# A change to a kernel

A Trainium2 kernel in raw Bass. Each change is traced through the code before it is run; then its result is given, and at the end why.

## The inputs

From the reference program:

~~~python
kernel_name = 'mk_xattn_ffn_d1_seqx_r4_5a819e'
~~~

The reference program's inputs, by name, type and shape:

~~~text
x: float32 [128, 128, 256]
ctx_1024: float32 [128, 128, 256]
L0_xattn_Wq: float32 [256, 256]
L0_xattn_bq: float32 [256]
L0_xattn_Wk: float32 [256, 256]
L0_xattn_bk: float32 [256]
L0_xattn_Wv: float32 [256, 256]
L0_xattn_bv: float32 [256]
L0_xattn_rel_emb: float32 [16, 249]
L0_ffn_gate_w: float32 [16, 256]
L0_ffn_Wg: float32 [16, 512, 256]
L0_ffn_Wu: float32 [16, 512, 256]
L0_ffn_Wd: float32 [16, 256, 512]
L0_ffn_Ws_g: float32 [512, 256]
L0_ffn_Ws_u: float32 [512, 256]
L0_ffn_Ws_d: float32 [256, 512]
~~~

## The kernel

This version passes the check below. Parts that the changes do not touch are left out, as marked.

~~~python
import concourse.bass as bass
from concourse import mybir
from contextlib import ExitStack
B, S, D = 128, 128, 256
H = 16
DK = D // H
E = 16
F = 512
CAP = S * 2 // E
P = 128
DC = D // P
FC = F // P
# ... lines 13 to 15 left out
LW = 32
SCALE = -float(DK) ** -0.5
EPS = 1e-5
LOWEST = -3.0e38
MAXLEN = 125
RELS = 2 * S - 1
# ... lines 22 to 29 left out
def wait(eng, sem, n):
    if not (isinstance(n, int) and n <= 0):
        eng.wait_ge(sem, n)
def count(eng, n):
    if not isinstance(n, int):
        eng.compute_val(n)
    return n
def at_least(b, n):
    return not isinstance(b, int) or b >= n
def below(b, n):
    return not isinstance(b, int) or b < n
# ... lines 41 to 53 stand in the diff
    with ExitStack() as ctx:
        def sb(name, shape, dt=fp32):
# ... lines 56 to 68 stand in the diff
        parity = sb("parity", [P, 2])
# ... lines 70 to 85 stand in the diff
        pT = [sb(f"pT{s}", [P, G, GH, S]) for s in range(2)]
        oT = [sb(f"oT{s}", [P, G, P]) for s in range(2)]
        rinv = [sb(f"rinv{s}", [P, H]) for s in range(2)]
        att = [sb(f"att{s}", [P, D]) for s in range(2)]
        x1 = sh.x1
        st2 = [sb(f"st2{s}", [P, 6]) for s in range(2)]
        mv2 = [sb(f"mv2{s}", [P, 2]) for s in range(2)]
# ... lines 93 to 98 stand in the diff
        o_ps = sh.low[:, 1, :].rearrange("p (g t) -> p g t", t=P)
# ... lines 100 to 106 stand in the diff
        bv_ld = sem("bv_ld")
        rel_ld = [sem(f"rel_ld{g}") for g in range(G)]
        par0 = sem("par0")
# ... lines 110 to 117 stand in the diff
        eps1 = sem("eps1")
        rstd1 = sem("rstd1")
# ... lines 120 to 127 stand in the diff
        max_done = [sem(f"max_done{g}") for g in range(G)]
        exp_done = [sem(f"exp_done{g}") for g in range(G)]
# ... lines 130 to 138 left out
        stats2 = sem("stats2")
        eps2 = sem("eps2")
        rstd2 = sem("rstd2")
        x2_done = sem("x2_done")
        x2t_done = sem("x2t_done")
        x2T_done = sem("x2T_done")
        lgp_done = sem("lgp_done")
        lg_done = sem("lg_done")
# ... lines 147 to 173 stand in the diff
                sp.wait_ge(x1_done, b + 1)
                sp.dma_start(x1_d[b], x1[s % 2][:, :]).then_inc(x1_st[s % 2], 16)
                sp.wait_ge(x2_done, b + 1)
                sp.dma_start(xn_d[b], x2[s % 2][:, :]).then_inc(x2_st[s % 2], 16)
            def store_rows_T(b, s):
                sp.wait_ge(x2T_done, b + 1)
                sp.dma_start(xT_d[:, b], x2T[s % 4][:, :, :]).then_inc(x2T_st[s % 4], 16)
            def store_logits(b):
# ... lines 182 to 193 stand in the diff
                    for n in range(2):
                        for k in range(4):
                            sp.wait_ge(x2T_st[k], 16 * (n + 1))
# ... lines 197 to 202 stand in the diff
                if isinstance(b, int) and b == B:
                    for k in range(4):
                        sp.wait_ge(x2T_st[k], 16 * 3)
                    sp.wait_ge(x1_st[0], 16 * 2)
                    sp.wait_ge(x1_st[1], 16 * 2)
                    steps.load_residual(0, 0)
                if isinstance(b, int) and b == B + 1:
                    steps.load_tokens(2, 0)
                if live(b - 2):
# ... lines 212 to 218 stand in the diff
        def gpsimd(pool):
            pool.memset(ident[:, :], 0.0).then_inc(sh.ident0, 1)
            pool.memset(parity[:, :], 0.0).then_inc(par0, 1)
            pool.memset(scale[:, :], SCALE).then_inc(par0, 1)
            pool.memset(ppow[:, :], -0.5).then_inc(par0, 1)
            pool.memset(epsc[:, :], EPS).then_inc(par0, 1)
            pool.wait_ge(sh.ident0, 1)
            pool.affine_select(out=ident[:, :], in_=ident[:, :], compare_op=ALU.not_equal, fill=1.0,
                               base=0, pattern=[[-1, P]], channel_multiplier=1).then_inc(sh.ident_made, 1)
# ... lines 228 to 249 stand in the diff
                    pool.wait_ge(x1_st[s % 2], 16 * (rounds(b, s, 2) - 1))
                pool.tensor_tensor(x1[s % 2][:, :], att[s % 2][:, :], xb[s % 4][:, :], ALU.add).then_inc(x1_done, 1)
            def second_norm(b, s):
                ready, used, stored = count(pool, b + 1), count(pool, b - 1), count(pool, 16 * (rounds(b, s, 2) - 1))
                pool.wait_ge(bv_ld, 16)
                pool.wait_ge(rstd2, ready)
                wait(pool, x2t_done, used)
                wait(pool, x2_st[s % 2], stored)
                pool.tensor_scalar(x2[s % 2][:, :], x1[s % 2][:, :], mv2[s % 2][:, 0:1], rs2[s % 2][:, 0:1],
                                   ALU.subtract, ALU.mult).then_inc(x2_done, 1)
# ... lines 260 to 274 stand in the diff
            def raise_clock():
                for n in range(10):
# ... lines 277 to 322 stand in the diff
                if g < 2:
                    wait(pe, pT_done[g + 2], b)
                elif g == 2:
                    if below(b, B - 1):
# ... lines 327 to 333 stand in the diff
                        pe.wait_ge(att_done, b)
                    else:
                        pe.wait_ge(pT_done[1], 1)
                for j in range(GH):
                    last = pe.transpose(ring[g % 2][:, j, :], pr[s % 2][:, g, j, :], ident[:, :])
                last.then_inc(pt_done[g], 1)
            def project_v(b, s):
# ... lines 341 to 350 stand in the diff
                wait(pe, oT_done, b)
                for g in range(G):
                    pe.wait_ge(pT_done[g], b + 1)
                    for j in range(GH):
                        last = pe.matmul(o_ps[32 * j:32 * j + 32, g, :], v1[s % 2][:, head_of(g, j), :],
                                         pT[s % 2][:, g, j, :], start=True, stop=True)
                last.then_inc(av_done, 1)
            def outputs_back(b, s):
                pe.wait_ge(oT_done, b + 1)
                if below(b, B - 1):
# ... lines 361 to 363 left out
                for g in range(G):
                    last = pe.transpose(ring[1][:, g, :], oT[s % 2][:, g, :], ident[:, :])
                last.then_inc(o2_done, 1)
            def logits(b):
                pe.wait_ge(x2T_done, b + 1)
                pe.wait_ge(pT_done[0], b + 4 if below(b, B - 3) else B)
                if not below(b, B - 3):
# ... lines 371 to 373 left out
                for c in range(DC):
                    for j in range(4):
                        last = pe.matmul(lg_ps[LW * j:LW * j + LW, :], gate_s[:, c, :], x2T[j][:, c, :],
                                         start=c == 0, stop=c == DC - 1)
                last.then_inc(lgp_done, 1)
            def body(b, s):
                if isinstance(b, int) and b == B - 1:
# ... lines 381 to 388 stand in the diff
                    transposes(b + 2, s + 2)
                if live(b):
                    probs_T(b, s, 0)
                if live(b - 1):
                    weigh_values(b - 1, s - 1)
# ... lines 394 to 403 stand in the diff
                if live(b - 2) and below(b, B + 1):
                    rows_T(b - 2, s - 2)
                if live(b):
                    probs_T(b, s, 3)
                    probs_T(b, s, 2)
# ... lines 409 to 437 left out
                pe.wait_ge(att_done, B)
# ... lines 439 to 453 stand in the diff
                wait(act, av_done, b - 1)
                act.activation(v1[s % 2][:, :, 0:DK], v_ps.rearrange("p (h d) -> p h d", d=DK),
                               ACT.Copy).then_inc(v1_done, 1)
            def logits_out(b):
                act.wait_ge(lgp_done, b // 4 + 1 if isinstance(b, int) else (b - 3) // 4 + 1)
                act.wait_ge(v_done, b + 5 if below(b, B - 4) else B)
                if at_least(b, 4):
                    act.wait_ge(lg_st, 16 * (b // 4 if isinstance(b, int) else (b - 3) // 4))
                act.activation(lg[:, :], lg_ps, ACT.Copy).then_inc(lg_done, 1)
            def rows(b, s):
# ... lines 464 to 466 left out
                if at_least(b, 4):
                    act.wait_ge(x2T_st[s % 4], 16 * (rounds(b, s, 4) - 1))
                act.activation(x2T[s % 4][:, :, :], front[:, DC:2 * DC, :], ACT.Copy).then_inc(x2T_done, 1)
            def exps(b, s, g):
                wait(act, pt_done[g], b - 1)
                for j in range(GH):
                    act.wait_ge(max_done[g], GH * b + j + 1)
                    act.activation(pr[s % 2][:, g, j, :], sc[s % 2][:, g, j, :], ACT.Exp,
                                   bias=nmax[s % 2][:, g, j:j + 1], scale=-1.0).then_inc(exp_done[g], 1)
            def probs_out(b, s, g):
                act.wait_ge(pt_done[g], b + 1)
                wait(act, av_done, b - 1)
                act.activation(pT[s % 2][:, g, :, :], ring[0][:, :, :], ACT.Copy).then_inc(pT_done[g], 1)
            def outputs(b, s):
# ... lines 481 to 486 stand in the diff
            def body(b, s):
                if isinstance(b, int) and b == B - 1:
                    return last_batches()
                if isinstance(b, int) and b >= B:
                    return
                if live(b):
                    exps(b, s, 1)
                if live(b + 2):
                    front_T(b + 2, s + 2)
                if isinstance(b, int) and -2 <= b < 0:
                    negate_bias(2 * b + 4)
                    negate_bias(2 * b + 5)
                if live(b):
                    exps(b, s, 2)
                    probs_out(b, s, 0)
                if live(b - 1):
# ... lines 503 to 511 stand in the diff
                if live(b - 2):
                    rows(b - 2, s - 2)
                if live(b):
                    probs_out(b, s, 2)
                if isinstance(b, int) and b == B - 3:
                    steps.tokens_hi(0, 0)
            def last_batches():
# ... lines 519 to 524 left out
                rows(b - 2, s - 2)
# ... lines 526 to 533 left out
                rows(b - 1, s - 1)
# ... lines 535 to 540 left out
                rows(b, s)
# ... lines 542 to 545 left out
                steps.hidden_hi(1, 1, 2)
# ... lines 547 to 552 stand in the diff
                dve.bn_stats(st[s % 2][:, :], src[:, :]).then_inc(var, 1)
                ready = count(dve, b + 1)
                dve.wait_ge(v1_made, 5)
# ... lines 556 to 579 stand in the diff
                dve.wait_ge(s_done, ready)
                wait(dve, exp_done[g], used)
                for j in range(GH):
                    dve.tensor_tensor_reduce(out=sc[s % 2][:, g, j, :], in0=s_ps[g][:, j, :], in1=nbias[:, g, j, :],
                                             scale=1.0, scalar=-LOWEST, op0=ALU.add, op1=ALU.min,
# ... lines 585 to 589 left out
            def normalise(b, s):
# ... lines 591 to 594 left out
                dve.tensor_tensor(att[s % 2][:, :].rearrange("p (h d) -> p h d", d=DK), o_heads[:, :, 0:DK],
                                  rinv[s % 2][:, :].rearrange("p (h o) -> p h o", o=1).to_broadcast([P, H, DK]),
                                  ALU.mult).then_inc(att_done, 1)
            def stats_out(b, s):
                dve.wait_ge(x1_done, b + 1)
                wait(dve, x2_done, b - 1)
                stats(x1[s % 2], b, s, st2, mv2, var2, stats2)
            def parities():
                dve.wait_ge(sh.ident_made, 1)
                dve.wait_ge(par0, 4)
                blocks = ident[:, :].rearrange("p (a j d) -> p j a d", j=2, d=DK)
                for j in range(2):
                    dve.tensor_reduce(parity[:, j:j + 1], blocks[:, j, :, :], AX.XY, ALU.add).then_inc(const_dve, 1)
            def constants():
                dve.wait_ge(bqk_ld, 16 * 2)
                dve.wait_ge(const_dve, 2)
                dve.tensor_scalar(bq_neg[:, :], bq_s[:, :], SCALE, None, ALU.mult).then_inc(const_dve, 1)
                for j in range(2):
                    last = dve.tensor_scalar(bk_par[:, j, :], bk_s[:, :], parity[:, j:j + 1], None, ALU.mult)
                last.then_inc(const_dve, 1)
            def shared_weight_parts(k):
                dve.wait_ge(sh.loaded[k], 16)
                dve.tensor_copy(sh.hi[k][1][:, :], sh.raw[k][:, :]).then_inc(sh.hi_done, 1)
                dve.wait_ge(sh.hi_done, k + 1)
                dve.tensor_tensor(sh.lo[k][1][:, :], sh.raw[k][:, :], sh.hi[k][1][:, :].bitcast(fp32),
                                  ALU.subtract).then_inc(sh.lo_done, 1)
            dve.memset(gate_s[:, :, E:LW], 0.0).then_inc(v1_made, 1)
            for s in range(2):
                dve.memset(v1[s][:, :, DK + 1:VW], 0.0).then_inc(v1_made, 1)
                dve.memset(v1[s][:, :, DK:DK + 1], 1.0).then_inc(v1_made, 1)
            def body(b, s):
                if isinstance(b, int) and b == B - 1:
                    return last_batches()
                if isinstance(b, int) and b >= B:
                    return
                if live(b + 1):
                    add_bias_and_max(b + 1, s + 1, 0)
                    add_bias_and_max(b + 1, s + 1, 1)
                if live(b):
                    probs_out(b, s, 1)
                if live(b + 1):
                    add_bias_and_max(b + 1, s + 1, 2)
# ... lines 637 to 653 stand in the diff
                    stats_out(b - 1, s - 1)
                if isinstance(b, int) and 3 <= b < 6:
                    shared_weight_parts(b - 3)
# ... lines 657 to 682 left out
            batches(dve, body)
# ... lines 684 to 687 left out
def ffn_phase(nc, ctx, sem, sh, xT_d, x1_d, xn_rows, lg_d, w_src, out):
    Q = 4
    R = CAP // Q
    N = R * P
    SH = B // Q
# ... lines 693 to 695 left out
    def sb(name, shape, dt=fp32):
        return ctx.enter_context(nc.sbuf_tensor(name, shape, dt))
# ... lines 698 to 704 left out
    res = [sb(f"res{s}", [P, Q, D]) for s in range(2)]
    logit = sb("r_logit", [P, E, S])
    ex = sb("r_exp", [P, E, S])
    score = sb("r_score", [P, E, S])
    rest = sb("r_rest", [P, E, S])
    top = sb("r_max", [P, S])
    tot = sb("r_sum", [P, S])
    inv = sb("r_inv", [P, S])
# ... lines 713 to 721 left out
    yo = [sb(f"yo{s}", [P, Q, D]) for s in range(2)]
# ... lines 723 to 730 left out
    x_ld = sh.x_ld
# ... lines 732 to 769 left out
    def rounds(n, s):
        return n // 2 + 1 if isinstance(n, int) else (n - s) // 2 + 1
    def sync(sp):
        def load_tokens(n, s):
            wait(sp, xlo_done, n - 1)
            sp.dma_start(inp[s][:, :, :].rearrange("p b (c t) -> p b c t", c=DC), xT_d[:, bass.ds(n * Q, Q)]
                         ).then_inc(x_ld[s], 16)
# ... lines 777 to 783 left out
        def load_weight(e, k):
            sp.wait_ge(sh.lo_done, 3 * e + k + 1)
            sp.dma_start(sh.raw[k][:, :].rearrange("p (c n) -> p c n", c=DC if k < 2 else FC),
                         w_src[k][e].rearrange("(c p) n -> p c n", p=P)).then_inc(sh.loaded[k], 16)
# ... lines 788 to 814 left out
    def gpsimd(pool):
        pool.wait_ge(step, 1)
        pool.iota(first_row[:, :], pattern=[[0, 1]], base=0, channel_multiplier=S).then_inc(rows_made, 1)
# ... lines 818 to 823 left out
        def gather(n, e, es, q):
            ready, used = count(pool, e + 1), count(pool, n - SH - 1)
            pool.wait_ge(gidx_done, 1)
            if q == 0:
                pool.wait_ge(idx_done, ready)
            wait(pool, xt_done, used)
# ... lines 830 to 834 left out
        def scatter(n, e, es, q):
            ready = count(pool, n - SH + 1)
# ... lines 837 to 861 left out
        def body(n, e, es, q):
            if q == 1 and below(e, E - 1):
                indices(e + 1, 1 - es)
            if q < Q - 2:
                gather(n + 2, e, es, q + 2)
            elif below(e, E - 1):
                gather(n + 2, e + 1, 1 - es, q + 2 - Q)
            if q > 0:
                scatter(n - 1, e, es, q - 1)
            elif at_least(e, 1):
                scatter(n - 1, e - 1, 1 - es, Q - 1)
# ... lines 873 to 877 left out
    def tensor(pe):
        def slots_T(n, q):
# ... lines 880 to 882 left out
            for r in range(R):
                for c in range(DC):
                    last = pe.transpose(x_ps[:, c, r * P:(r + 1) * P], inp[q % 2][:, r, c * P:(c + 1) * P],
                                        ident[:, :])
            last.then_inc(xt_done, 1)
        def up(n, s, ws, f, weights_in):
# ... lines 889 to 892 left out
            for k, bank in ((0, g_ps[f % 2]), (1, u_ps[f % 2])):
                if f == 0 and weights_in is not None:
                    pe.wait_ge(sh.lo_done, weights_in + k + 1)
                parts = [(w, x, c) for c in range(DC)
                         for w, x in ((sh.hi, xhi), (sh.hi, xlo), (sh.lo, xhi))]
                for m, (w, x, c) in enumerate(parts):
                    last = pe.matmul(bank[:, :], w[k][ws][:, c * F + f * P:c * F + (f + 1) * P],
                                     x[s][:, c, :], start=m == 0, stop=m == len(parts) - 1)
            last.then_inc(gu_done, 1)
        def down(n, s, ws, weights_in, shared):
# ... lines 903 to 910 left out
            for r in range(Q):
                last = rows(y_ps[:, r, :], s, ws, r)
            last.then_inc(y_done, 1)
        def rows(acc, s, ws, r):
            parts = [(h, w, f) for f in range(FC)
                     for h, w in ((hhi, sh.hi), (hhi, sh.lo), (hlo, sh.hi))]
            for m, (h, w, f) in enumerate(parts):
                last = pe.matmul(acc, h[s][:, f, r * P:(r + 1) * P], w[2][ws][:, f * D:(f + 1) * D],
# ... lines 919 to 972 left out
    def scalar(act):
# ... lines 974 to 982 left out
        def out_half(n, e, es, q):
# ... lines 984 to 989 left out
            for r in range(R // 2):
                last = act.activation(yo[q % 2][:, r, :], y_ps[:, r, :], ACT.Copy,
                                      scale=w_e[es][:, q * R + r:q * R + r + 1])
# ... lines 993 to 1058 left out
    def vector(dve):
# ... lines 1060 to 1075 left out
        def choose(e0):
            done = 5 * e0
            pair = (e0, e0 + 1)
# ... lines 1079 to 1141 left out
        def hidden_lo(n, s, f):
# ... lines 1143 to 1145 left out
            dve.tensor_tensor(hlo[s][:, f, :], hid[f % 2], hhi[s][:, f, :].bitcast(fp32),
                              ALU.subtract).then_inc(hlo_done, 1)
        def finish(n, s):
            dve.wait_ge(y_done, n + 1)
            dve.wait_ge(r_ld[s], 16 * rounds(n, s))
            if at_least(n, 2):
                dve.wait_ge(o_st[s], 16 * (rounds(n, s) - 1))
            dve.tensor_tensor(yo[s][:, :, :], y_ps[:, :, :], res[s][:, :, :], ALU.add).then_inc(o_done, 1)
        def out_half(n, e, es, q):
            dve.wait_ge(y_done, n + 1)
            if at_least(n, SH + 2):
                dve.wait_ge(y_st[q % 2], 16 * R * (rounds(n - SH, q % 2) - 1))
# ... lines 1158 to 1160 left out
            for r in range(R // 2, R):
                last = dve.tensor_scalar(yo[q % 2][:, r, :], y_ps[:, r, :], w_e[es][:, q * R + r:q * R + r + 1],
                                         None, ALU.mult)
            last.then_inc(yb_done, 1)
        def late_row(n, r):
# ... lines 1166 to 1168 left out
            dve.wait_ge(y_st[q], 16 * R * (rounds(n - SH, q) - 1))
            k = (n - SH) % Q * R + r
            dve.tensor_scalar(yo[q][:, r, :], late_rows[r], w_e[1][:, k:k + 1], None, ALU.mult).then_inc(row_out[1], 1)
# ... lines 1172 to 1237 left out
class Shared:
    def __init__(self, nc, ctx, sem):
        def sb(name, shape, dt=fp32):
            return ctx.enter_context(nc.sbuf_tensor(name, shape, dt))
# ... lines 1242 to 1246 left out
        self.raw = [sb(f"w_raw{k}", [P, DC * F]) for k in range(3)]
        self.hi = [[sb(f"whi{k}{s}", [P, DC * F], f32r) for s in range(2)] for k in range(3)]
        self.lo = [[sb(f"wlo{k}{s}", [P, DC * F], f32r) for s in range(2)] for k in range(3)]
        self.loaded = [sem(f"w_loaded{k}") for k in range(3)]
        self.hi_done = sem("w_hi_done")
        self.lo_done = sem("w_lo_done")
        self.x1 = [sb(f"x1{s}", [P, D]) for s in range(2)]
        self.x2 = [sb(f"x2{s}", [P, D]) for s in range(2)]
        self.x2T = [sb(f"x2T{s}", [P, DC, P]) for s in range(4)]
        self.lg = sb("lg", [P, S])
# ... lines 1257 to 1260 left out
        self.inp = [sb(f"inp{s}", [P, 4, D]) for s in range(2)]
        self.xhi = [sb(f"xhi{s}", [P, DC, 4 * P], f32r) for s in range(2)]
        self.xlo = [sb(f"xlo{s}", [P, DC, 4 * P], f32r) for s in range(2)]
        self.x_ld = [sem(f"f_x_ld{s}") for s in range(2)]
# ... lines 1265 to 1267 left out
        self.low = ctx.enter_context(nc.psum_tensor("low", [P, DC, 4 * P], fp32))
        self.high = ctx.enter_context(nc.psum_tensor("high", [P, 4, D], fp32))
def program(nc, x, ctx_in, wq, bq, wk, bk, wv, bv, rel, gate, wg, wu, wd, sg, su, sd, out):
    x1_d = nc.dram_tensor("x1_rows", [B, S, D], fp32).ap()
    xn_d = nc.dram_tensor("normed_rows", [B, S, D], fp32).ap()
    xT_d = nc.dram_tensor("normed_rows_transposed", [P, B, DC, S], fp32).ap()
    lg_d = nc.dram_tensor("router_logits", [B // 4, 4 * LW, S], fp32).ap()
    with ExitStack() as ctx:
        def sem(name):
            return ctx.enter_context(nc.semaphore(name))
        sh = Shared(nc, ctx, sem)
        att = attention_phase(nc, sem, sh, x, ctx_in, wq, wk, wv, bq, bk, bv, rel, gate, x1_d, xn_d, xT_d, lg_d,
# ... lines 1280 to 1306 left out
_INS = ["x", "ctx_1024", "L0_xattn_Wq", "L0_xattn_bq", "L0_xattn_Wk", "L0_xattn_bk", "L0_xattn_Wv", "L0_xattn_bv",
        "L0_xattn_rel_emb", "L0_ffn_gate_w", "L0_ffn_Wg", "L0_ffn_Wu", "L0_ffn_Wd", "L0_ffn_Ws_g", "L0_ffn_Ws_u",
        "L0_ffn_Ws_d"]
def kernel(**inputs):
    import numpy as np
    import concourse.bacc as bacc
    from concourse.bass_utils import run_bass_kernel_spmd as run
    laid = {n: np.ascontiguousarray(inputs[n]) for n in _INS}
    for n in [_INS[1]] + _INS[9:]:
        laid[n] = np.ascontiguousarray(np.swapaxes(laid[n], -1, -2))
    rel = laid["L0_xattn_rel_emb"]
    n_rel = rel.shape[1]
    at = [j + n_rel if j < 0 else min(j, n_rel - 1) for j in range(MAXLEN - S, MAXLEN - S + RELS)]
    for n in ("L0_xattn_Wq", "L0_xattn_Wk"):
        laid[n] = np.ascontiguousarray(laid[n].reshape(D, G, DC, 2 * DK).transpose(0, 2, 1, 3).reshape(D, D))
# ... lines 1322 to 1328 stand in the diff
    out = nc.dram_tensor("out_0", (B, S, D), fp32, kind="ExternalOutput").ap()
    program(nc, *args, out)
    r = run(nc, [{f"in_{n}": laid[n] for n in _INS}], core_ids=[0])
    return r.results[0]["out_0"]
~~~

## The check

Each version is built for the chip and then run in the instruction-level simulator with its race detector on. The run must end, and the outputs must be finite and agree with the reference within bounds. A version can fail by a data race, a semaphore race, a deadlock, NaN or inf, wrong values, a read of memory that it has not written, or a refusal by the build. The simulator fills memory that was never written with NaN and refuses most reads of bytes that still belong to an earlier tile.

## Change 1, to the kernel above

~~~diff
--- before.py
+++ after.py
@@ -41,13 +41,13 @@
 def live(b):
     return not isinstance(b, int) or 0 <= b < B
 def batches(eng, body):
-    for b in range(-5, 8):
-        body(b, b % 4)
-    with eng.Fori(2, B // 4 - 2) as i:
-        for s in range(4):
-            body(4 * i + s, s)
+    for b in range(-7, 8):
+        body(b, b % 8)
+    with eng.Fori(1, B // 8 - 1) as i:
+        for s in range(8):
+            body(8 * i + s, s)
     for b in range(B - 8, B + 3):
-        body(b, b % 4)
+        body(b, b % 8)
 class Steps:
     pass
 def attention_phase(nc, sem, sh, x, ctx_in, wq, wk, wv, bq, bk, bv, rel, gate, x1_d, xn_d, xT_d, lg_d, shared_w):
@@ -56,13 +56,11 @@
             return ctx.enter_context(nc.sbuf_tensor(name, shape, dt))
         ident, nbias, gate_s = sh.ident, sh.nbias, sh.gate_s
         sc0 = sb("sc0", [P, G, GH, S])
-        xt = [sb(f"xt{s}", [P, D]) for s in range(4)]
-        ct = [sb(f"ct{s}", [P, DC, S]) for s in range(4)]
+        xt = [sb(f"xt{s}", [P, D]) for s in range(8)]
         pr0 = sb("pr0", [P, G, GH, S])
         sc = [sc0, sb("sc1", [P, G, GH, S])]
+        ct = [sb(f"ct{k}", [P, DC, 2, S]) for k in range(2)]
         wq_s = sb("wq_s", [P, DC, D])
-        wk_s = sb("wk_s", [P, DC, D])
-        wv_s = sb("wv_s", [P, DC, D])
         bq_s = sb("bq_s", [P, DC])
         bk_s = sb("bk_s", [P, DC])
         bv_all = sb("bv_all", [P, D])
@@ -70,16 +68,16 @@
         bq_neg = sb("bq_neg", [P, DC])
         bk_par = sb("bk_par", [P, 2, DC])
         scale = sb("scale", [P, 1])
-        ppow = sb("ppow", [P, 1])
-        epsc = sb("epsc", [P, 1])
+        ppow = sb("ppow", [P, 2])
+        epsc = sb("epsc", [P, 2])
         warm = sb("warm", [P, 1])
         xb = [sb(f"xb{s}", [P, D]) for s in range(4)]
         xn = [sb(f"xn{s}", [P, D]) for s in range(2)]
         st1 = [sb(f"st1{s}", [P, 6]) for s in range(2)]
-        mv1 = [sb(f"mv1{s}", [P, 2]) for s in range(2)]
-        rs1 = [sb(f"rs1{s}", [P, 2]) for s in range(2)]
+        mv1 = [sb(f"mv1{k}", [P, 2, 2]) for k in range(2)]
+        rs1 = [sb(f"rs1{k}", [P, 2, 2]) for k in range(2)]
         xT = [sb(f"xT{s}", [P, DC, P]) for s in range(2)]
-        qk = [sb(f"qk{s}", [P, DC, 3, P]) for s in range(2)]
+        qk = [sb(f"qk{k}", [P, 2, DC, 3, P]) for k in range(2)]
         v1 = [sb(f"v1{s}", [P, H, VW]) for s in range(2)]
         nmax = [sb(f"nmax{s}", [P, G, GH]) for s in range(2)]
         pr = [pr0, sb("pr1", [P, G, GH, S])]
@@ -93,6 +91,15 @@
         rs2 = [sb(f"rs2{s}", [P, 2]) for s in range(2)]
         x2 = sh.x2
         x2T, lg = sh.x2T, sh.lg
+        def pairs_of(tile):
+            return [tile[:, k * 2 * D:(k + 1) * 2 * D].rearrange("p (c b t) -> p c b t", c=DC, b=2) for k in range(2)]
+        def halves_of(tile):
+            return [tile[:, k * 2 * D:(k + 1) * 2 * D].rearrange("p (c n) -> p c n", c=DC) for k in range(2)]
+        c_hi = pairs_of(sh.hi[0][0]) + pairs_of(sh.hi[1][0])
+        c_lo = pairs_of(sh.lo[0][0]) + pairs_of(sh.lo[1][0])
+        wk_in, wv_in = halves_of(sh.raw[2])
+        wk_hi, wv_hi = halves_of(sh.hi[2][0])
+        wk_lo, wv_lo = halves_of(sh.lo[2][0])
         s_ps = [bank[:, :].rearrange("p (j t) -> p j t", t=S) for bank in sh.banks]
         ring = [sh.high[:, 2 * k:2 * k + 2, :].rearrange("p a (c t) -> p (a c) t", t=P) for k in range(2)]
         front = sh.low[:, 0, :].rearrange("p (a t) -> p a t", t=P)
@@ -100,7 +107,8 @@
         v_ps = sh.high[:, 0, :]
         lg_ps = ring[0][:, DC, :]
         o_heads = sh.high[:, 2:4, :].rearrange("p a (h d) -> p (a h) d", d=VW)
-        wqk_ld = sem("wqk_ld")
+        wq_ld = sem("wq_ld")
+        wk_ld = sem("wk_ld")
         bqk_ld = sem("bqk_ld")
         wv_ld = sem("wv_ld")
         gate_ld = sem("gate_ld")
@@ -110,8 +118,12 @@
         v1_made = sem("v1_made")
         const_dve = sem("const_dve")
         nbias_done = sem("nbias_done")
-        x_ld = [sem(f"x_ld{s}") for s in range(4)]
-        c_ld = [sem(f"c_ld{s}") for s in range(4)]
+        x_ld = [sem(f"x_ld{s}") for s in range(8)]
+        c_ld = [sem(f"c_ld{k}") for k in range(2)]
+        chi_done = sem("chi_done")
+        clo_done = sem("clo_done")
+        whi_done = sem("kv_hi_done")
+        wlo_done = sem("kv_lo_done")
         xb_done = sem("xb_done")
         var1 = sem("var1")
         stats1 = sem("stats1")
@@ -120,8 +132,11 @@
         xn_done = sem("xn_done")
         t_done = sem("t_done")
         xT_done = sem("xT_done")
-        qk_done = sem("qk_done")
-        qkT_done = sem("qkT_done")
+        q_done = sem("q_done")
+        qT_done = sem("qT_done")
+        k_done = sem("k_done")
+        ke_done = sem("ke_done")
+        ko_done = sem("ko_done")
         v_done = sem("v_done")
         v1_done = sem("v1_done")
         s_done = sem("s_done")
@@ -147,27 +162,30 @@
         x1_st, x2_st, x2T_st, lg_st = sh.x1_st, sh.x2_st, sh.x2T_st, sh.lg_st
         def rounds(b, s, of):
             return b // of + 1 if isinstance(b, int) else (b - s % of) // of + 1
+        def pair(b, s):
+            return (b - s % 2) // 2
+        def part_slots(b, s, m, j):
+            return qk[s // 2 % 2][:, :, m, j, :]
         def sync(sp, steps):
             def load_x(b, s):
-                wait(sp, xn_done, b - 3)
-                wait(sp, xb_done, b - 3)
-                sp.dma_start(xt[s % 4][:, :], x[b]).then_inc(x_ld[s % 4], 16)
+                wait(sp, xn_done, b - 7)
+                wait(sp, xb_done, b - 7)
+                sp.dma_start(xt[s % 8][:, :], x[b]).then_inc(x_ld[s % 8], 16)
             def load_ctx(b, s):
-                wait(sp, v_done, b - 3)
-                sp.dma_start(ct[s % 4][:, :, :], ctx_in[b].rearrange("(c p) t -> p c t", p=P)
-                             ).then_inc(c_ld[s % 4], 16)
+                wait(sp, clo_done, pair(b - 2, s))
+                sp.dma_start(ct[s // 2 % 2][:, :, :, :],
+                             ctx_in[pair(b, s)]).then_inc(c_ld[s // 2 % 2], 16)
             def load_bias(g):
                 sp.dma_start(nbias[:, g, :, :], bass.AP(rel.tensor, g * GH * RELS, [[1, P], [RELS, GH], [1, S]])
                              ).then_inc(rel_ld[g], 16)
             def load_constants(b):
-                if b == -4:
+                if b == -6:
                     load_bias(0)
                     sp.dma_start(bv_all[:, :], bass.AP(bv.tensor, 0, [[0, P], [1, D]])).then_inc(bv_ld, 16)
+                elif b == -4:
+                    load_bias(1)
+                    load_bias(2)
                 elif b == -3:
-                    load_bias(1)
-                    sp.dma_start(wv_s[:, :, :], wv.rearrange("(c p) n -> p c n", p=P)).then_inc(wv_ld, 16)
-                    load_bias(2)
-                elif b == -2:
                     load_bias(3)
                     sp.dma_start(gate_s[:, :, 0:E], gate.rearrange("(c p) n -> p c n", p=P)).then_inc(gate_ld, 16)
             def store_rows(b, s):
@@ -182,12 +200,16 @@
                 sp.wait_ge(lg_done, b // 4 + 1 if isinstance(b, int) else (b - 3) // 4 + 1)
                 sp.dma_start(lg_d[b // 4 if isinstance(b, int) else (b - 3) // 4], lg[:, :]).then_inc(lg_st, 16)
             def body(b, s):
-                if live(b + 5):
-                    load_x(b + 5, s + 5)
-                if isinstance(b, int) and b == -5:
+                if isinstance(b, int) and b == -7:
+                    load_x(0, 0)
                     load_ctx(0, 0)
-                elif live(b + 4) and not (isinstance(b, int) and b == -4):
-                    load_ctx(b + 4, s + 4)
+                    load_x(1, 1)
+                elif isinstance(b, int) and b == -6:
+                    load_ctx(2, 2)
+                elif live(b + 7):
+                    load_x(b + 7, s + 7)
+                if s % 2 == 0 and live(b + 8) and not (isinstance(b, int) and b < -5):
+                    load_ctx(b + 8, s + 8)
                 if isinstance(b, int) and b < -1:
                     load_constants(b)
                 if isinstance(b, int) and b == B - 8:
@@ -197,6 +219,7 @@
                         sp.dma_start(sh.inp[n][:, :, :].rearrange("p b (c t) -> p b c t", c=DC), xT_d[:, 4 * n:4 * n + 4]
                                      ).then_inc(sh.x_ld[n], 16)
                 if isinstance(b, int) and b == 0:
+                    sp.wait_ge(wlo_done, 2)
                     for k in range(3):
                         sp.dma_start(sh.raw[k][:, :].rearrange("p (c n) -> p c n", c=DC if k < 2 else FC),
                                      shared_w[k].rearrange("(c p) n -> p c n", p=P)).then_inc(sh.loaded[k], 16)
@@ -212,7 +235,7 @@
                     store_rows(b - 2, s - 2)
                 if live(b - 3):
                     store_rows_T(b - 3, s - 3)
-                if s == 3 and live(b - 4):
+                if s % 4 == 3 and live(b - 4):
                     store_logits(b - 4)
             batches(sp, body)
             store_logits(B - 1)
@@ -228,22 +251,39 @@
             pool.wait_ge(par0, 4)
             def inverse_root(b, s, stats, mv, rs, eps, rstd):
                 pool.wait_ge(stats, b + 1)
-                pool.tensor_tensor(rs[s % 2][:, 1:2], mv[s % 2][:, 1:2], epsc[:, :], ALU.add).then_inc(eps, 1)
+                pool.tensor_tensor(rs[s % 2][:, 1:2], mv[s % 2][:, 1:2], epsc[:, 0:1], ALU.add).then_inc(eps, 1)
                 pool.wait_ge(eps, b + 1)
-                pool.tensor_tensor(rs[s % 2][:, 0:1], rs[s % 2][:, 1:2], ppow[:, :], ALU.pow).then_inc(rstd, 1)
+                pool.tensor_tensor(rs[s % 2][:, 0:1], rs[s % 2][:, 1:2], ppow[:, 0:1], ALU.pow).then_inc(rstd, 1)
+            def first_roots(b, s):
+                k = s // 2 % 2
+                pool.wait_ge(stats1, b + 2)
+                pool.tensor_tensor(rs1[k][:, :, 1], mv1[k][:, :, 1], epsc[:, :], ALU.add).then_inc(eps1, 1)
+                pool.wait_ge(eps1, pair(b, s) + 1)
+                pool.tensor_tensor(rs1[k][:, :, 0], rs1[k][:, :, 1], ppow[:, :], ALU.pow).then_inc(rstd1, 1)
             def keep_residual(b, s):
                 if isinstance(b, int) and b == 0:
                     pool.wait_ge(bv_ld, 16)
-                pool.wait_ge(x_ld[s % 4], 16 * rounds(b, s, 4))
+                pool.wait_ge(x_ld[s % 8], 16 * rounds(b, s, 8))
                 wait(pool, x1_done, b - 3)
-                pool.tensor_tensor(xb[s % 4][:, :], xt[s % 4][:, :], bv_all[:, :], ALU.add).then_inc(xb_done, 1)
+                pool.tensor_tensor(xb[s % 4][:, :], xt[s % 8][:, :], bv_all[:, :], ALU.add).then_inc(xb_done, 1)
             def norm_in(b, s):
-                ready, used = count(pool, b + 1), count(pool, b - 1)
+                k = s // 2 % 2
+                ready, used = count(pool, pair(b, s) + 1), count(pool, b - 1)
                 pool.wait_ge(par0, 4)
                 pool.wait_ge(rstd1, ready)
                 wait(pool, t_done, used)
-                pool.tensor_scalar(xn[s % 2][:, :], xt[s % 4][:, :], mv1[s % 2][:, 0:1], rs1[s % 2][:, 0:1],
+                pool.tensor_scalar(xn[s % 2][:, :], xt[s % 8][:, :], mv1[k][:, s % 2, 0:1], rs1[k][:, s % 2, 0:1],
                                    ALU.subtract, ALU.mult).then_inc(xn_done, 1)
+            def ctx_hi(b, s):
+                loaded, used = count(pool, 16 * rounds(b, s, 4)), count(pool, b - 6)
+                pool.wait_ge(par0, 4)
+                pool.wait_ge(c_ld[s // 2 % 2], loaded)
+                wait(pool, v_done, used)
+                pool.tensor_copy(c_hi[s // 2 % 4], ct[s // 2 % 2][:, :, :, :]).then_inc(chi_done, 1)
+            def ctx_lo(b, s):
+                pool.wait_ge(chi_done, pair(b, s) + 1)
+                pool.tensor_tensor(c_lo[s // 2 % 4], ct[s // 2 % 2][:, :, :, :], c_hi[s // 2 % 4].bitcast(fp32),
+                                   ALU.subtract).then_inc(clo_done, 1)
             def residual(b, s):
                 pool.wait_ge(att_done, b + 1)
                 if at_least(b, 2):
@@ -260,15 +300,28 @@
             def body(b, s):
                 if live(b + 3):
                     norm_in(b + 3, s + 3)
-                if live(b - 1):
-                    residual(b - 1, s - 1)
-                if live(b + 3):
-                    keep_residual(b + 3, s + 3)
-                if live(b + 4):
-                    inverse_root(b + 4, s + 4, stats1, mv1, rs1, eps1, rstd1)
-                if live(b - 1):
-                    inverse_root(b - 1, s - 1, stats2, mv2, rs2, eps2, rstd2)
-                    second_norm(b - 1, s - 1)
+                if s % 2 == 0:
+                    if live(b - 1):
+                        residual(b - 1, s - 1)
+                    if live(b + 4):
+                        first_roots(b + 4, s + 4)
+                    if live(b - 1):
+                        inverse_root(b - 1, s - 1, stats2, mv2, rs2, eps2, rstd2)
+                        second_norm(b - 1, s - 1)
+                    if live(b + 6) and not (isinstance(b, int) and b == -6):
+                        ctx_hi(b + 6, s + 6)
+                else:
+                    if live(b + 2):
+                        keep_residual(b + 2, s + 2)
+                    if live(b - 1):
+                        residual(b - 1, s - 1)
+                    if live(b + 3):
+                        keep_residual(b + 3, s + 3)
+                    if live(b - 1):
+                        inverse_root(b - 1, s - 1, stats2, mv2, rs2, eps2, rstd2)
+                        second_norm(b - 1, s - 1)
+                    if live(b + 5) and not (isinstance(b, int) and b == -5):
+                        ctx_lo(b + 5, s + 5)
             batches(pool, body)
         def tensor(pe, steps):
             pe.wait_ge(sh.ident_made, 1)
@@ -277,46 +330,52 @@
                     pe.matmul(s_ps[0][:, n % GH, :], ident[:, :], ident[:, :], start=True, stop=True)
             def transposes(b, s):
                 pe.wait_ge(xn_done, b + 1)
-                wait(pe, qkT_done, b)
-                wait(pe, x2T_done, b - 4)
+                wait(pe, qT_done, b)
                 for c in range(DC):
                     last = pe.transpose(front[:, c, :], xn[s % 2][:, c * P:(c + 1) * P], ident[:, :])
                 last.then_inc(t_done, 1)
-            def project(w, src, o):
+            def project_q(b, s):
+                pe.wait_ge(xT_done, b + 1)
+                if isinstance(b, int) and b == 0:
+                    pe.wait_ge(wq_ld, 16)
                 for m in range(DC):
                     for c in range(DC):
-                        last = pe.matmul(front[:, o + m, :], w[:, c, m * P:(m + 1) * P], src[:, c, :],
+                        last = pe.matmul(front[:, m, :], wq_s[:, c, m * P:(m + 1) * P], xT[s % 2][:, c, :],
                                          start=c == 0, stop=c == DC - 1)
-                return last
-            def project_qk(b, s):
-                pe.wait_ge(xT_done, b + 1)
-                if isinstance(b, int) and b == 0:
-                    project(wq_s, xT[0], 0).then_inc(qk_done, 1)
-                    return
-                pe.wait_ge(c_ld[s % 4], 16 * rounds(b, s, 4))
-                project(wq_s, xT[s % 2], 0)
-                project(wk_s, ct[s % 4], DC).then_inc(qk_done, 1)
-            def first_keys():
-                pe.wait_ge(c_ld[0], 16)
-                pe.wait_ge(wqk_ld, 16 * 2)
-                project(wk_s, ct[0], DC)
+                last.then_inc(q_done, 1)
+            def project_k(h, s):
+                m = s % 2
+                if isinstance(h, int) and h == 0:
+                    pe.wait_ge(wlo_done, 1)
+                pe.wait_ge(clo_done, pair(h, s) + 1)
+                wait(pe, ke_done, h)
+                wait(pe, ko_done, h)
+                wait(pe, x2T_done, h - 5)
+                parts = [(w, x, c) for c in range(DC) for w, x in ((wk_hi, c_hi), (wk_hi, c_lo), (wk_lo, c_hi))]
+                for n, (w, x, c) in enumerate(parts):
+                    last = pe.matmul(front[:, DC:2 * DC, :], w[:, c, m * P:(m + 1) * P], x[s // 2 % 4][:, c, :, :],
+                                     start=n == 0, stop=n == len(parts) - 1)
+                last.then_inc(k_done, 1)
             def rows_T(b, s):
                 pe.wait_ge(x2_done, b + 1)
-                pe.wait_ge(qkT_done, b + 5 if below(b, B - 4) else B)
-                if not below(b, B - 4):
+                for done in (ke_done, ko_done):
+                    pe.wait_ge(done, b + 6 if below(b, B - 5) else B)
+                if not below(b, B - 5):
                     pe.wait_ge(x2T_done, b)
                 for c in range(DC):
                     last = pe.transpose(front[:, DC + c, :], x2[s % 2][:, c * P:(c + 1) * P], ident[:, :])
                 last.then_inc(x2t_done, 1)
             def scores(b, s):
-                pe.wait_ge(qkT_done, b + 1)
+                pe.wait_ge(qT_done, b + 1)
+                pe.wait_ge(ke_done, b - s % 2 + 2)
+                pe.wait_ge(ko_done, b - s % 2 + 2)
                 for c in range(DC):
                     for g in range(G):
                         if c == 0:
                             wait(pe, max_done[g], GH * b)
                         rows = slice(32 * g, 32 * g + 32)
-                        last = pe.matmul(s_ps[g][:, 2 * c:2 * c + 2, :], qk[s % 2][rows, c, 0, :],
-                                         qk[s % 2][rows, c, 1:3, :], start=True, stop=True)
+                        last = pe.matmul(s_ps[g][:, 2 * c:2 * c + 2, :], qk[s // 2 % 2][rows, s % 2, c, 0, :],
+                                         qk[s // 2 % 2][rows, s % 2, c, 1:3, :], start=True, stop=True)
                 last.then_inc(s_done, 1)
             def probs_T(b, s, g):
                 pe.wait_ge(exp_done[g], GH * (b + 1))
@@ -327,7 +386,7 @@
                         pe.wait_ge(v1_done, b + 2)
                     else:
                         pe.wait_ge(pT_done[0], B)
-                    if s == 2 and at_least(b, 6):
+                    if s % 4 == 2 and at_least(b, 6):
                         pe.wait_ge(lg_done, (b - 2) // 4)
                 else:
                     if at_least(b, 1):
@@ -341,10 +400,12 @@
                 if at_least(b, 1):
                     pe.wait_ge(pT_done[0], b)
                 else:
-                    pe.wait_ge(wv_ld, 16)
-                pe.wait_ge(c_ld[s % 4], 16 * rounds(b, s, 4))
-                for c in range(DC):
-                    last = pe.matmul(v_ps, ct[s % 4][:, c, :], wv_s[:, c, :], start=c == 0, stop=c == DC - 1)
+                    pe.wait_ge(wlo_done, 2)
+                pe.wait_ge(clo_done, pair(b, s) + 1)
+                parts = [(x, w, c) for c in range(DC) for x, w in ((c_hi, wv_hi), (c_hi, wv_lo), (c_lo, wv_hi))]
+                for n, (x, w, c) in enumerate(parts):
+                    last = pe.matmul(v_ps, x[s // 2 % 4][:, c, s % 2, :], w[:, c, :],
+                                     start=n == 0, stop=n == len(parts) - 1)
                 last.then_inc(v_done, 1)
             def weigh_values(b, s):
                 pe.wait_ge(v1_done, b + 1)
@@ -381,8 +442,6 @@
                     return last_batches()
                 if isinstance(b, int) and b >= B:
                     return
-                if isinstance(b, int) and b == -2:
-                    first_keys()
                 if live(b + 1):
                     scores(b + 1, s + 1)
                 if live(b + 2):
@@ -394,10 +453,12 @@
                 if live(b):
                     probs_T(b, s, 1)
                 if live(b + 2):
-                    project_qk(b + 2, s + 2)
+                    project_q(b + 2, s + 2)
+                if live(b + 3):
+                    project_k(b + 3, s + 3)
                 if live(b - 1):
                     outputs_back(b - 1, s - 1)
-                if s == 2 and live(b - 3) and below(b, B):
+                if s % 4 == 2 and live(b - 3) and below(b, B):
                     logits(b - 3)
                 if live(b + 1):
                     project_v(b + 1, s + 1)
@@ -439,15 +500,16 @@
             raise_clock()
             batches(pe, body)
         def scalar(act, steps):
-            for dst, src in ((wk_s, wk), (wq_s, wq)):
-                act.dma_start(dst[:, :, :], src.rearrange("(c p) n -> p c n", p=P)).then_inc(wqk_ld, 16)
+            act.dma_start(wk_in, wk.rearrange("(c p) n -> p c n", p=P)).then_inc(wk_ld, 16)
+            act.dma_start(wq_s[:, :, :], wq.rearrange("(c p) n -> p c n", p=P)).then_inc(wq_ld, 16)
             act.dma_start(bq_s[:, :], bq).then_inc(bqk_ld, 16)
             act.dma_start(bk_s[:, :], bk).then_inc(bqk_ld, 16)
+            act.dma_start(wv_in, wv.rearrange("(c p) n -> p c n", p=P)).then_inc(wv_ld, 16)
             act.wait_ge(par0, 4)
-            act.activation(warm[:, :], ppow[:, :], ACT.Exp)
+            act.activation(warm[:, :], ppow[:, 0:1], ACT.Exp)
             def front_T(b, s):
                 act.wait_ge(t_done, b + 1)
-                wait(act, qk_done, b - 1)
+                wait(act, q_done, b - 1)
                 act.activation(xT[s % 2][:, :, :], front[:, 0:DC, :], ACT.Copy).then_inc(xT_done, 1)
             def values(b, s):
                 act.wait_ge(v_done, b + 1)
@@ -481,6 +543,20 @@
                 act.wait_ge(av_done, b + 1)
                 wait(act, o2_done, b - 1)
                 act.activation(oT[s % 2][:, :, :], o_ps[:, :, :], ACT.Copy).then_inc(oT_done, 1)
+            def odd_keys(h, s):
+                m = s % 2
+                act.wait_ge(k_done, h + 1)
+                wait(act, s_done, h - m - 2)
+                if isinstance(h, int) and h == 0:
+                    act.wait_ge(const_dve, 4)
+                act.activation(part_slots(h, s, m, 2), front[:, DC:2 * DC, :], ACT.Identity,
+                               bias=bk_par[:, 1, m:m + 1], scale=parity[:, 1:2]).then_inc(ko_done, 1)
+            def first_ctx_hi():
+                act.wait_ge(c_ld[0], 16)
+                act.activation(c_hi[0], ct[0][:, :, :, :], ACT.Copy).then_inc(chi_done, 1)
+            def weights_hi(hi, src, ld):
+                act.wait_ge(ld, 16)
+                act.activation(hi, src, ACT.Copy).then_inc(whi_done, 1)
             def negate_bias(g):
                 act.wait_ge(rel_ld[g], 16)
                 act.activation(nbias[:, g, :, :], nbias[:, g, :, :], ACT.Copy, scale=-1.0).then_inc(nbias_done, 1)
@@ -503,9 +579,13 @@
                     outputs(b - 1, s - 1)
                 if live(b):
                     exps(b, s, 3)
+                if live(b + 3):
+                    odd_keys(b + 3, s + 3)
+                if isinstance(b, int) and b == -3:
+                    weights_hi(wv_hi, wv_in, wv_ld)
                 if live(b + 1):
                     values(b + 1, s + 1)
-                if s == 2 and live(b - 3):
+                if s % 4 == 2 and live(b - 3):
                     logits_out(b - 3)
                 if live(b + 1):
                     exps(b + 1, s + 1, 0)
@@ -547,6 +627,8 @@
                 steps.hidden(1, 3)
                 steps.hidden_hi(1, 1, 3)
             act.wait_ge(v1_made, 5)
+            first_ctx_hi()
+            weights_hi(wk_hi, wk_in, wk_ld)
             batches(act, body)
         def vector(dve, steps):
             def stats(src, b, s, st, mv, var, done):
@@ -556,24 +638,33 @@
                 dve.wait_ge(var, ready)
                 dve.bn_aggr(mv[s % 2][:, :], st[s % 2][:, :]).then_inc(done, 1)
             def stats_in(b, s):
-                dve.wait_ge(x_ld[s % 4], 16 * rounds(b, s, 4))
-                wait(dve, xn_done, b - 1)
-                stats(xt[s % 4], b, s, st1, mv1, var1, stats1)
-            def queries_and_keys(b, s):
-                dve.wait_ge(qk_done, b + 1)
-                wait(dve, s_done, b - 1)
-                if isinstance(b, int) and b == 0:
+                dve.wait_ge(x_ld[s % 8], 16 * rounds(b, s, 8))
+                wait(dve, xn_done, b - 3)
+                dve.bn_stats(st1[s % 2][:, :], xt[s % 8][:, :]).then_inc(var1, 1)
+                ready = count(dve, b + 1)
+                dve.wait_ge(v1_made, 5)
+                dve.wait_ge(var1, ready)
+                dve.bn_aggr(mv1[s // 2 % 2][:, s % 2, :], st1[s % 2][:, :]).then_inc(stats1, 1)
+            def queries(b, s):
+                dve.wait_ge(q_done, b + 1)
+                wait(dve, s_done, b - 3)
+                dve.scalar_tensor_tensor(qk[s // 2 % 2][:, s % 2, :, 0, :], front[:, 0:DC, :], scale[:, 0:1],
+                                         bq_neg[:, :].rearrange("p (c o) -> p c o", o=1).to_broadcast([P, DC, P]),
+                                         ALU.mult, ALU.add).then_inc(qT_done, 1)
+            def even_keys(h, s):
+                m = s % 2
+                dve.wait_ge(k_done, h + 1)
+                wait(dve, s_done, h - m - 2)
+                if isinstance(h, int) and h == 0:
                     dve.wait_ge(const_dve, 4)
-                    dve.wait_ge(qk_done, 1)
-                dve.scalar_tensor_tensor(qk[s % 2][:, :, 0, :], front[:, 0:DC, :], scale[:, 0:1],
-                                         bq_neg[:, :].rearrange("p (c o) -> p c o", o=1).to_broadcast([P, DC, P]),
-                                         ALU.mult, ALU.add)
-                for j in range(2):
-                    last = dve.scalar_tensor_tensor(
-                        qk[s % 2][:, :, 1 + j, :], front[:, DC:2 * DC, :], parity[:, j:j + 1],
-                        bk_par[:, j, :].rearrange("p (c o) -> p c o", o=1).to_broadcast([P, DC, P]),
-                        ALU.mult, ALU.add)
-                last.then_inc(qkT_done, 1)
+                dve.tensor_scalar(part_slots(h, s, m, 1), front[:, DC:2 * DC, :], parity[:, 0:1],
+                                  bk_par[:, 0, m:m + 1], ALU.mult, ALU.add).then_inc(ke_done, 1)
+            def first_ctx_lo():
+                dve.wait_ge(chi_done, 1)
+                dve.tensor_tensor(c_lo[0], ct[0][:, :, :, :], c_hi[0].bitcast(fp32), ALU.subtract).then_inc(clo_done, 1)
+            def weights_lo(n, lo, hi, src):
+                dve.wait_ge(whi_done, n)
+                dve.tensor_tensor(lo, src, hi.bitcast(fp32), ALU.subtract).then_inc(wlo_done, 1)
             def add_bias_and_max(b, s, g):
                 ready, used = count(dve, b + 1), count(dve, GH * (b - 1))
                 dve.wait_ge(nbias_done, g + 1)
@@ -637,17 +728,23 @@
                 if isinstance(b, int) and b == -3:
                     constants()
                 if live(b + 2):
-                    queries_and_keys(b + 2, s + 2)
+                    queries(b + 2, s + 2)
+                if live(b + 3):
+                    even_keys(b + 3, s + 3)
+                if isinstance(b, int) and b == -2:
+                    weights_lo(2, wv_lo, wv_hi, wv_in)
                 if isinstance(b, int) and b == B - 2:
                     steps.tokens_lo(0, 0)
                 if live(b - 1):
                     normalise(b - 1, s - 1)
                 if live(b + 1):
                     add_bias_and_max(b + 1, s + 1, 3)
-                if live(b + 4):
-                    stats_in(b + 4, s + 4)
-                if isinstance(b, int) and b == -4:
+                if live(b + 5):
+                    stats_in(b + 5, s + 5)
+                if isinstance(b, int) and b == -5:
                     parities()
+                    first_ctx_lo()
+                    weights_lo(1, wk_lo, wk_hi, wk_in)
                 if live(b):
                     probs_out(b, s, 3)
                 if live(b - 1):
@@ -1322,7 +1419,7 @@
     for n in ("L0_xattn_bq", "L0_xattn_bk"):
         laid[n] = np.ascontiguousarray(laid[n].reshape(G, DC, 2 * DK).transpose(0, 2, 1).reshape(P, DC))
     laid["L0_xattn_rel_emb"] = np.ascontiguousarray(rel[:, at])
-    laid[_INS[1]] = np.ascontiguousarray(laid[_INS[1]][:, :, ::-1])
+    laid[_INS[1]] = np.ascontiguousarray(laid[_INS[1]][:, :, ::-1].reshape(B // 2, 2, DC, P, S).transpose(0, 3, 2, 1, 4))
     nc = bacc.Bacc("TRN2", target_bir_lowering=False, num_devices=1)
     args = [nc.dram_tensor(f"in_{n}", laid[n].shape, mybir.dt.from_np(laid[n].dtype), kind="ExternalInput").ap()
             for n in _INS]
~~~

### Trace

1. The hunks in order.
 - `batches`: prologue -7..7, `Fori(1, B // 8 - 1)` with 8 bodies, tail from 120.
 - Tiles: `xt` 8 slots; `ct` two pair tiles; `wk_s`, `wv_s` removed; `ppow`, `epsc` two columns; `mv1`, `rs1`, `qk` per pair.
 - Views: `c_hi`, `c_lo`, `wk_*`, `wv_*` over `sh.hi`, `sh.lo`, `sh.raw[2]`.
 - Semaphores: `wq_ld`, `wk_ld`, `chi_done`, `clo_done`, `whi_done`, `wlo_done`, `q_done`, `qT_done`, `k_done`, `ke_done`, `ko_done`.
 - Sync: new load distances; `wlo_done` wait before the shared weights.
 - Pool: `first_roots`, `ctx_hi`, `ctx_lo`, even and odd bodies.
 - PE: `project_q`, `project_k`, split-precision `project_v`, changed waits on `front`.
 - ACT: `odd_keys`, first context and weight hi parts. DVE: `queries`, `even_keys`, lo parts, `stats_in` one batch earlier.
 - Host: context laid out by pair.

2. Loop cover. `Fori(1, 15)` gives b = 8..119, between 7 and 120. At b = -7, s = 1, so `s + 7` is 8 and names x slot 0. In a symbolic body `rounds(b + 7, s + 7, 8)` subtracts `(s + 7) % 8` and divides exactly. No batch is skipped: x 0 and 1 load at -7, nothing at -6, x 2 at -5. Context pairs 0 and 1 load at -7 and -6, pair 2 at -4. Closed.

3. Slot reuse. `load_x(b)` reuses the slot of b - 8 and waits `xn_done`, `xb_done` for b - 7. `load_ctx` for pair p waits `clo_done >= p - 1`, which covers pair p - 2. `ctx_hi` for batch b waits `v_done >= b - 6`, covering b - 8 and b - 7; `project_k` of those is earlier on PE. `even_keys` and `odd_keys`, which write through `part_slots`, wait `s_done >= h - m - 2`, the end of the pair two earlier. `queries` waits `s_done >= b - 3` against b - 4. All agree.

4. Is `st1` still protected, now that `stats_in` waits only `xn_done >= b - 3`? `bn_stats(b)` overwrites what `bn_aggr(b - 2)` read. Between them DVE executed `dve.wait_ge(var1, ready)` for b - 1, met by `bn_stats(b - 1)`, issued after that `bn_aggr`. The VectorE queue is strict FIFO, and a held completion of a later instruction covers it. `rs1` is covered too: `first_roots(b)` waits `stats1 >= b + 2`, and `stats_in(b + 1)` waited for `xn(b - 3)`.

5. Can `chi_done >= 1` be met by the wrong increment? ACT increments it in `first_ctx_hi`, Pool in `ctx_hi(2)` at b = -4. Before that, Pool runs `first_roots(0)`, waiting `stats1 >= 2`. The second `stats1` increment is from DVE body -4, after `first_ctx_lo` at -5 waited on `chi_done`. The ACT increment is therefore first. The same path puts DVE's `clo_done` before Pool's. `whi_done` has ACT alone and `wlo_done` DVE alone. Closed.

6. First writers. `bk_par` and `bq_neg` are ready at `const_dve` 4: two from `parities` at -5, two from `constants` at -3; `even_keys(0)` at -3 waits for 4. `raw[2]` is overwritten by the shared weights only after `wlo_done >= 2`, and both hi copies precede both lo subtractions. Shared parts go to `sh.hi[k][1]`; the context uses index 0. When expert weights take index 0 lies in omitted lines.

7. Shapes. `sh.hi[0][0]` is 1024 columns; two 512-column pieces view as c=2, b=2, t=128. Host data is (pair, P, DC, 2, S), matching `ct`. `project_k` with m = h % 2 writes 256 columns, two batches, into `front[:, 2:4, :]`; `part_slots` picks `[:, :, m, j, :]`, two batches by 128. `scores` reads `[rows, s % 2, c, 0 or 1:3]`. The values are indexed correctly. For space, `qk` grows 6 KiB, `xt` 4 KiB, and 4 KiB of weights go; the total cannot be formed from the printed lines.

8. Progress. PE body b needs `q_done(b + 2)` handled by DVE `queries(b + 2)`, then `k_done(b + 3)` by DVE and ACT, before `rows_T(b - 2)` with `ke_done >= b + 4`. Pool's `first_roots(b + 4)` waits for `stats_in(b + 5)`, which precedes `stats_out(b - 1)` on DVE and needs only older `xn`. No cycle appears.

9. The `front` bank. `front = sh.low[:, 0, :]` is 512 fp32 = 2048 bytes, exactly one PSUM bank holding q columns 0..255 and k or row columns 256..511. The Trainium skill's page "PSUM — Partial Sum Buffer" says two different engines on one bank and quadrant at once collide even at disjoint columns, read against read included. Does the new order keep one engine in the bank?

10. In PE body 4, `project_q(6, ..)` ends with `last.then_inc(q_done, 1)`, reaching 7. DVE `queries(6)` waits `q_done >= 7`, then reads `front[:, 0:DC, :]`. PE continues at once with `project_k(7)`. Its waits are `clo_done >= 4`, `ke_done >= 7`, `ko_done >= 7`, `x2T_done >= 2`. `ke_done` 7 comes from `even_keys(6)`, in DVE body 3, before `queries(6)`. No wait names `qT_done >= 7`. So PE can write columns 256..511 while DVE reads 0..255 of the same bank and all four quadrants. Before the change `qk_done` was posted after both projections, so DVE read only after PE had finished.

11. After `k_done` reaches 8, DVE `even_keys(7)` and ACT `odd_keys(7)` both wait `k_done >= 8` and both read `front[:, DC:2 * DC, :]`. Neither waits for `ke_done` or `ko_done` of the other. These are two readers of the same bank and bytes, unordered. Formerly DVE alone read the keys.

12. `transposes` lost `wait(pe, x2T_done, b - 4)`. In PE body 5, `transposes(7)` needs `xn_done >= 8` and `qT_done >= 7`, while ACT `rows(2)`, late in ACT body 4, may still read `front[:, 2:4, :]`. The preceding `scores(6)` waits on maxima and keys, none of which come after `rows(2)`. The byte hazard is held by `wait(pe, x2T_done, h - 5)` in `project_k`; the bank is not.

13. Could the passing kernel already have shared banks this way? Its printed evacuations separate engines by bank: ACT `probs_out` reads `ring[0]`, DVE `o_heads` lies in `ring[1]`, and the `out_half` pair splits `y_ps` rows 0..1 and 2..3 at the bank boundary. `logits_out` also waits `v_done`, although `v_ps` and `lg_ps` are disjoint columns of one bank. The new accesses depart from that discipline.

14. Weighing. Indices, reuse, semaphore counts and first writes close. The unordered accesses to `front` recur every batch; step 10 is met first, as early as body -2 with `queries(0)` beside `project_k(1)`. In bytes alone the accesses are disjoint or reads, so the outcome depends on the check treating the bank as the unit, as the chip does. The forecast is a PSUM bank conflict.

Verdict before the run: it fails with a data race (chance of passing: 42 in 100).

### Result

The version failed with a data race.

~~~text
PsumBankConflict: PSUM bank conflict (core 0): DVE READ(low) and the earlier Activation READ(low) both use PSUM bank 4, partitions 0-31, and nothing orders them: the earlier instruction is Activation instruction #9 and engine DVE is only synchronized with Activation instructions through #8.
Prior Instruction I-9634 : ACT Activation wait:S[const_dve]>=4 out=[dt.float32@qk0_set+256:[[1536, 128], [768, 2], [1, 128]]] in=[dt.float32@low_set+256:[[1024, 128], [1, 256]], dt.float32@bk_par_set+2:[[4, 128], [1, 1]], dt.float32@parity_set+1:[[2, 128], [1, 1]], 0] func=ActivationFunctionType.Identity  update:S[ko_done]++1
Current Instruction I-12546 : DVE TensorScalarPtr wait:S[const_dve]>=4 out=[dt.float32@qk0_set+128:[[1536, 128], [768, 2], [1, 128]]] in=[dt.float32@low_set+256:[[1024, 128], [1, 256]], dt.float32@parity_set:[[2, 128], [1, 1]], dt.float32@bk_par_set:[[4, 128], [1, 1]]] op0=AluOpType.mult reverse0=False op1=AluOpType.add reverse1=False apply_transpose=False is_tensor_scalar_addr=False is_scalar_tensor_tensor=False is_tensor_tensor_scan=False negate_second_output=False  update:S[ke_done]++1
~~~

## Trying a fix

Step 11 found it: the message's bank 4 readers are ACT I-9634, `odd_keys(0)`, and DVE I-12546, `even_keys(0)`. A repair must order them, close steps 10 and 12, and cover `queries(B - 1)` before `rows_T(B - 5)` and the keys before `transposes`.

~~~diff
--- before.py
+++ after.py
@@ -332,4 +332,7 @@
                 pe.wait_ge(xn_done, b + 1)
                 wait(pe, qT_done, b)
+                for done in (ke_done, ko_done):
+                    pe.wait_ge(done, b + 1)
+                wait(pe, x2T_done, b - 4)
                 for c in range(DC):
                     last = pe.transpose(front[:, c, :], xn[s % 2][:, c * P:(c + 1) * P], ident[:, :])
@@ -351,4 +354,5 @@
                 wait(pe, ke_done, h)
                 wait(pe, ko_done, h)
+                wait(pe, qT_done, h)
                 wait(pe, x2T_done, h - 5)
                 parts = [(w, x, c) for c in range(DC) for w, x in ((wk_hi, c_hi), (wk_hi, c_lo), (wk_lo, c_hi))]
@@ -361,4 +365,5 @@
                 for done in (ke_done, ko_done):
                     pe.wait_ge(done, b + 6 if below(b, B - 5) else B)
+                pe.wait_ge(qT_done, b + 5 if below(b, B - 4) else B)
                 if not below(b, B - 5):
                     pe.wait_ge(x2T_done, b)
@@ -547,4 +552,5 @@
                 m = s % 2
                 act.wait_ge(k_done, h + 1)
+                act.wait_ge(ke_done, h + 1)
                 wait(act, s_done, h - m - 2)
                 if isinstance(h, int) and h == 0:
~~~

The bank now passes in one chain: transposes, `front_T`, `project_q`, `queries`, `project_k`, `even_keys`, `odd_keys`, `rows_T`, `rows`. Each new wait names work issued earlier in its engine's order, and counts stop at B, so no deadlock appears. What remains is a fault hidden behind this one, most likely where the left-out tail reuses the bank or the index 0 weight tiles that now hold the context. That leaves a pass more likely than not. Chance of passing: 77 in 100.

The patched version passed the check.

The run confirms that the patched waits clear the reported race and leave no fault that the check sees; the patched version was not run on a chip. The patch cures the fault. It gives up the overlap of `even_keys` with `odd_keys`, of `queries` with `project_k` and of `rows` with the next `transposes`. The split itself stays. The forecast's left-out tail was a guess, and no hidden fault showed. That the bank stays ordered in the last batches rests on left-out lines and on the run. No wait was tested alone.

## Why change 1 failed

The Trainium skill's PSUM page gives the rule: two engines on one bank and quadrant must be kept apart, reads against reads included. Before the change DVE alone evacuated the keys, in `queries_and_keys`. After it ACT reads the same columns in `odd_keys`, and neither `even_keys` nor `odd_keys` waits for the other. A chip could be harmed too, where the two reads overlap in time: that page measured ScalarE read with VectorE read raising PSUM_COLLISION, with mostly wrong data. This kernel was not run on a chip.

The trace in hindsight. The forecast was right. Step 11 names the reported pair, using h = 7.

Step 14 is false: "step 10 is met first, as early as body -2". The step 11 pair already occurs in body -3, at h = 0, and that is the pair in the message.

Step 6 is false: "both hi copies precede both lo subtractions". `weights_lo(1, ...)` waits only `whi_done` at 1 and stands in DVE body -5, while the `wv_hi` copy stands in ACT body -3. Each copy precedes its own subtraction, so the conclusion holds.

Step 13 is false where it says "Its printed evacuations separate engines by bank". In the kernel before the change ACT (`front_T`, `rows`) and DVE (`queries_and_keys`) both read the `front` bank, and semaphore waits such as those on `qk_done`, `qkT_done` and `x2T_done` kept them apart.

The result settles step 14's doubt for this pair: the check counts two reads of one bank. The hazards of steps 10 and 12 were not reported; the patched version orders both. Step 6 left expert-weight timing to omitted lines, and step 7 left the space total open; the failing version was already built and run, and the patched version passed.

To carry over. When a change splits the evacuation of one PSUM bank between ScalarE and VectorE, or splits one completion semaphore into several for parts of that bank, check that every pair of accesses by different engines to the same bank and quadrant is ordered, reads against reads included, and start at the first trip.
